# A change to a kernel

A Trainium2 kernel in Tile for eight cores. Each change is traced through the code before it is run; then its result is given, and at the end why.

## The inputs

From the reference program:

~~~python
kernel_name = 'mk_seq_preln_d1_jaxref_r8_d16aee'
_drawn_inputs = setup_float32
def setup_float32(seed: int=0):
    np.random.seed(seed)
    _w = jnp.asarray
    def _L0_attn_setup():
        import jax, jax.numpy as jnp
        import numpy as np
        LN_EPS = 1e-05
        def _phi(x):
            return jax.nn.elu(x) + 1.0
        key = jax.random.key(0)
        ks = jax.random.split(key, 5)
        B, N, D = (4, 1024, 128)
        s = 1.0 / np.sqrt(D)
        return {'H': jax.random.normal(ks[0], (B, N, D), dtype=jnp.float32), 'W_qkv': jax.random.normal(ks[1], (3 * D, D), dtype=jnp.float32) * s, 'b_qkv': jax.random.normal(ks[2], (3 * D,), dtype=jnp.float32) * 0.01, 'W_proj': jax.random.normal(ks[3], (D, D), dtype=jnp.float32) * s, 'b_proj': jax.random.normal(ks[4], (D,), dtype=jnp.float32) * 0.01, 'gamma': jnp.ones((D,), dtype=jnp.float32), 'beta': jnp.zeros((D,), dtype=jnp.float32)}
    _L0_attn_in = _L0_attn_setup()
    def _L0_ffn_setup():
        import jax, jax.numpy as jnp
        import numpy as np
        D_MODEL = 128
        HIDDEN = 512
        N_EXPERTS = 8
        TOP_K = 2
        key = jax.random.key(0)
        k_x, k_r, k_w1, k_w2 = jax.random.split(key, 4)
        x = jax.random.normal(k_x, (2, 128, D_MODEL), dtype=jnp.float32)
        Wr = jax.random.normal(k_r, (D_MODEL, N_EXPERTS), dtype=jnp.float32) * 0.02
        W1 = jax.random.normal(k_w1, (N_EXPERTS, D_MODEL, HIDDEN), dtype=jnp.float32) * 0.02
        W2 = jax.random.normal(k_w2, (N_EXPERTS, HIDDEN, D_MODEL), dtype=jnp.float32) * 0.02
        return {'x': x, 'Wr': Wr, 'W1': W1, 'W2': W2}
    _L0_ffn_in = _L0_ffn_setup()
    _d = {'L0_attn_H': _L0_attn_in['H'], 'L0_attn_W_qkv': _L0_attn_in['W_qkv'], 'L0_attn_b_qkv': _L0_attn_in['b_qkv'], 'L0_attn_W_proj': _L0_attn_in['W_proj'], 'L0_attn_b_proj': _L0_attn_in['b_proj'], 'L0_attn_gamma': _L0_attn_in['gamma'], 'L0_attn_beta': _L0_attn_in['beta'], 'L0_ffn_Wr': _L0_ffn_in['Wr'], 'L0_ffn_W1': _L0_ffn_in['W1'], 'L0_ffn_W2': _L0_ffn_in['W2']}
    _x0 = _d['L0_attn_H']
    _d['L0_attn_H'] = jax.random.normal(jax.random.fold_in(jax.random.key(0), 1), (16, 256, 128), dtype=_x0.dtype)
    del _x0
    return _d
def setup_float32(seed=0):
    import zlib
    import numpy as np
    out = dict(_drawn_inputs(seed))
    spreads = {'L0_attn_gamma': (1.0, 0.2), 'L0_attn_beta': (0.0, 0.1)}
    factors = {'L0_ffn_Wr': 4.756, 'L0_ffn_W1': 4.547, 'L0_ffn_W2': 4.492}
    for name, (base, spread) in spreads.items():
        noise = np.random.default_rng([zlib.crc32(name.encode()), seed]).standard_normal(out[name].shape)
        drawn = base * np.exp(spread * noise) if base else spread * noise
        out[name] = jnp.asarray(drawn.astype(out[name].dtype))
    for name, factor in factors.items():
        out[name] = (out[name] * factor).astype(out[name].dtype)
    return out
def setup_inputs():
    return {k: jnp.asarray(v).astype(jnp.bfloat16) for k, v in setup_float32(0).items()}
~~~

## The kernel

This version passes the check below.

~~~python
import numpy as np
import ml_dtypes
import concourse.tile as tile
import concourse.bass as bass
from concourse import mybir
from concourse.libnrt import PhysicalAddress, get_dma_mask_from_physical, logical_to_physical_core_id
BF = mybir.dt.bfloat16
F32 = mybir.dt.float32
F16 = mybir.dt.float16
I32 = mybir.dt.int32
ALU = mybir.AluOpType
ACT = mybir.ActivationFunctionType
AX = mybir.AxisListType
ET = mybir.EngineType
GROUP = [list(range(8))]
NS = 960
BIG = 12582912.0
def input_shard_spec():
    return {"L0_attn_H": (("core_a", "core_b", "hbm"), None, None)}
def _consts():
    p = np.arange(128)
    ident = np.eye(128)
    cen = ident - 1.0 / 128
    ltri = p[:, None] < p[None, :]
    h_row = p // 8
    h_col = (p // 8 % 4) * 4 + p // 32
    m = h_row[:, None] == h_col[None]
    e = np.arange(8)
    ehx = np.tile(np.concatenate([np.tile(e / 2.0, 4), -0.25 * np.ones(8)])[None], (128, 1))
    cb = np.concatenate([ident, cen, m, ltri, ehx], 1).astype(ml_dtypes.bfloat16)
    sel = np.zeros((128, 128))
    sel[p, p // 64 * 64 + p % 2 * 32 + p % 64 // 2] = 1
    sel = sel.astype(ml_dtypes.bfloat16)
    mha = (p // 8 % 4)[:, None] == np.arange(4)[None]
    slot = p[:, None] + 128 * np.arange(8)[None]
    k = np.arange(7)
    row = np.concatenate([
        64 + 64 * e,
        [0], np.full(8, -BIG - 1),
        (k[:, None] + 6 - e[None]).ravel(),
    ])
    cf = np.concatenate([mha, slot, np.tile(row[None], (128, 1))], 1).astype(np.float32)
    return cb, sel, cf
def kernel(tc, ins, outs):
    nc = tc.nc
    H, Wqkv, bqkv = ins["L0_attn_H"], ins["L0_attn_W_qkv"], ins["L0_attn_b_qkv"]
    Wp, bp = ins["L0_attn_W_proj"], ins["L0_attn_b_proj"]
    gamma, beta = ins["L0_attn_gamma"], ins["L0_attn_beta"]
    Wr, W1, W2 = ins["L0_ffn_Wr"], ins["L0_ffn_W1"], ins["L0_ffn_W2"]
    out = outs[0]
    V, S, G, PE = nc.vector, nc.scalar, nc.gpsimd, nc.tensor
    cb_np, sel_np, cf_np = _consts()
    cbd = nc.inline_tensor(cb_np, name="cbd")
    seld = nc.inline_tensor(sel_np, name="seld")
    cfd = nc.inline_tensor(cf_np, name="cfd")
    with (
        tc.sbuf_pool(name="sb", bufs=1) as sb,
        tc.manual_schedule(engines={ET.PE, ET.SP, ET.Activation, ET.DVE, ET.Pool}),
    ):
        def T(shape, dt, name):
            return sb.tile(shape, dt, name=name)
        S.preload_act_table_set("natural_log_exp_and_others")
        h_sb = T([128, 4, 128], BF, "h_sb")
        for b in range(2):
            nc.sync.dma_start(out=h_sb[b * 64:(b + 1) * 64], in_=H[b].rearrange("(t r) d -> r t d", t=4))
        cb = T([128, 552], BF, "cb")
        nc.sync.dma_start(out=cb[:], in_=cbd[:, :])
        wq_sb = T([128, 3, 128], BF, "wq_sb")
        nc.sync.dma_start(out=wq_sb[:], in_=Wqkv[:, :].rearrange("(s p) c -> p s c", p=128))
        wp_sb = T([128, 128], BF, "wp_sb")
        nc.sync.dma_start(out=wp_sb[:], in_=Wp[:, :])
        wr_sb = T([128, 8], BF, "wr_sb")
        nc.sync.dma_start(out=wr_sb[:], in_=Wr[:, :])
        ga_c = T([128, 1], BF, "ga_c")
        nc.sync.dma_start(out=ga_c[:], in_=gamma[:, None])
        cf = T([128, 85], F32, "cf")
        nc.sync.dma_start(out=cf[:], in_=cfd[:, :])
        be_b = T([128, 128], BF, "be_b")
        nc.sync.dma_start(out=be_b[:], in_=beta[None, :].to_broadcast([128, 128]))
        bp_c = T([128, 1], BF, "bp_c")
        nc.sync.dma_start(out=bp_c[:], in_=bp[:, None])
        be_c = T([128, 1], BF, "be_c")
        nc.sync.dma_start(out=be_c[:], in_=beta[:, None])
        ga_b = T([128, 128], BF, "ga_b")
        nc.sync.dma_start(out=ga_b[:], in_=gamma[None, :].to_broadcast([128, 128]))
        wall = T([128, 2, 8, 512], BF, "wall")
        wo = T([128, 7, 2, 512], BF, "wo")
        sel = T([128, 2, 2, 32], BF, "sel")
        for e in range(8):
            nc.sync.dma_start(out=wall[:, 0, e], in_=W1[e])
        nc.sync.dma_start(out=sel[:], in_=seld[:, :].rearrange("p (a b c) -> p a b c", a=2, b=2))
        for e in range(0, 8, 2):
            nc.sync.dma_start(out=wall[:, 1, e:e + 2].rearrange("p e (c d) -> p (e c) d", c=4), in_=W2[e:e + 2].rearrange("e (c p) d -> p (e c) d", p=128))
        bqz = T([128, 384], BF, "bqz")
        V.memset(bqz[:], 0.0)
        zw = T([128, 512], BF, "zw")
        V.memset(zw[:], 0.0)
        V.memset(bqz[0:2, 0:256], 1.0)
        onesq = T([128, 128], BF, "onesq")
        V.memset(onesq[:], 1.0)
        ones16 = T([128, 128], F16, "ones16")
        V.memset(ones16[:], 1.0)
        vx = T([128, 4, 132], BF, "vx")
        V.memset(vx[:, :, 128:132], 1.0)
        lg = T([128, 4, 9], F32, "lg")
        V.memset(lg[:], -3e38)
        rst = T([128, 4, 9], F32, "rst")
        V.memset(rst[:], 0.0)
        V.memset(rst[:, :, 0:1], -3e38)
        eps = T([128, 1], F32, "eps")
        V.memset(eps[:], 1e-5)
        mone = T([128, 1], F32, "mone")
        V.memset(mone[:], -1.0)
        mo = T([128, 9], F32, "mo")
        V.memset(mo[:], 7.0)
        xg = T([128, 1024], BF, "xg")
        xz = T([128, 4, 128], BF, "xz")
        ysl = T([128, 8, 128], BF, "ysl")
        V.memset(ysl[64:128, 7], 0.0)
        every = [T([128, 8, 256], BF, f"every{a}") for a in range(2)]
        G.dma_start(out=bqz[0:1, 256:384].rearrange("o (hb ha v) -> o hb ha v", hb=4, ha=4),
                    in_=bqkv[256:384].rearrange("(ha hb v) -> hb ha v", hb=4, ha=4)[None])
        G.dma_start(out=bqz[0:1, 0:256], in_=bqkv[None, 0:256])
        ioi = T([128, NS], I32, "ioi")
        G.iota(ioi[:], pattern=[[1, NS]], base=0, channel_multiplier=0)
        iof = T([128, NS], F16, "iof")
        G.tensor_copy(iof[:], ioi[:])
        ident, cen, mask, ltri, ehx = cb[:, 0:128], cb[:, 128:256], cb[:, 256:384], cb[:, 384:512], cb[:, 512:552]
        mha, slot = cf[:, 0:4], cf[:, 4:12]
        thr8, soff, k56 = cf[:, 12:20], cf[:, 20:29], cf[:, 29:85].rearrange("p (k e) -> p k e", k=7)
        with tc.psum_pool(name="ps", bufs=1) as ps:
            def warm(n, tag, cols=256):
                wm = ps.tile([128, 512], F32, name=f"wm{nc.next_id()}", tag=tag)
                for _ in range(n):
                    PE.matmul(wm[:, 0:cols], lhsT=zw[:, 0:128], rhs=zw[:, 0:cols], start=True, stop=True)
            warm(13, "b1")
            HT_ps = ps.tile([128, 512], BF, name="HT_ps", tag="b2")
            for t in range(4):
                PE.transpose(HT_ps[:, t * 128:(t + 1) * 128], h_sb[:, t], ident)
            k_ps = [ps.tile([128, 2, 128], F32, name=f"k_ps{i}", tag=f"b{6 + i}") for i in range(2)]
            for i in range(2):
                PE.matmul(k_ps[i][:], lhsT=onesq[:], rhs=bqz[:, 128:256].unsqueeze(1).to_broadcast([128, 2, 128]), start=True, stop=False)
            wT_ps = ps.tile([128, 384], BF, name="wT_ps", tag="b1")
            for s in range(3):
                PE.transpose(wT_ps[:, s * 128:(s + 1) * 128], wq_sb[:, s], ident)
            wpz = T([128, 4, 128], BF, "wpz")
            wpv = wp_sb[:].rearrange("e (it ig i2 v) -> e it i2 ig v", it=2, ig=4, i2=2)
            def expand(eng, k):
                o, i = wpz[:, k].rearrange("p (a b c) -> p a b c", a=4, b=4), wpv[:, k // 2, k % 2].unsqueeze(2).to_broadcast([128, 4, 4, 8])
                eng.tensor_copy(o, i)
            st1 = T([128, 4, 6], F32, "st1")
            mv1 = T([128, 4, 2], F32, "mv1")
            r1 = T([128, 4], F32, "r1")
            xn = T([128, 4, 128], BF, "xn")
            for i in range(2):
                sl = slice(2 * i, 2 * i + 2)
                for t in (2 * i, 2 * i + 1):
                    V.bn_stats(st1[:, t], h_sb[:, t])
                for t in (2 * i, 2 * i + 1):
                    V.bn_aggr(mv1[:, t], st1[:, t])
                S.activation(r1[:, sl], mv1[:, sl, 1], ACT.Ln, bias=eps[:])
                S.activation(r1[:, sl], r1[:, sl], ACT.Exp, scale=-0.5)
            for k in range(4):
                expand(G, k)
            HT = T([128, 512], BF, "HT")
            for t in range(4):
                V.tensor_scalar(xn[:, t], h_sb[:, t], mv1[:, t, 0:1], r1[:, t:t + 1], op0=ALU.subtract, op1=ALU.mult)
            wT = T([128, 384], BF, "wT")
            S.copy(wT[:, 0:256], wT_ps[:, 0:256])
            S.copy(
                wT[:, 256:384].rearrange("p (hb ha v) -> p ha hb v", hb=4, ha=4),
                wT_ps[:, 256:384].rearrange("p (ha hb v) -> p ha hb v", hb=4, ha=4),
            )
            wc_ps = ps.tile([128, 8], F32, name="wc_ps", tag="b4")
            PE.matmul(wc_ps[:], lhsT=cen, rhs=wr_sb[:], start=True, stop=True)
            wrc = T([128, 8], F32, "wrc")
            S.copy(wrc[:], wc_ps[:])
            wz1_ps = ps.tile([128, 4, 128], F32, name="wz1_ps", tag="b0")
            wzb = T([128, 4, 128], BF, "wzb")
            gaf = T([128, 1], F32, "gaf")
            G.tensor_copy(gaf[:], ga_c[:])
            gm9 = T([128, 9], F32, "gm9")
            G.tensor_scalar(gm9[:, 8:9], gaf[:], 1.0 / 128, None, op0=ALU.mult)
            G.tensor_scalar(gm9[:, 0:8], wrc[:], gaf[:], None, op0=ALU.mult)
            gmb = T([128, 9], BF, "gmb")
            G.tensor_copy(gmb[:], gm9[:])
            gml = T([128, 9], BF, "gml")
            G.tensor_tensor(gml[:], gm9[:], gmb[:], op=ALU.subtract)
            wrh = T([128, 8], BF, "wrh")
            G.tensor_copy(wrh[:], wrc[:])
            wrl = T([128, 8], BF, "wrl")
            G.tensor_tensor(wrl[:], wrc[:], wrh[:], op=ALU.subtract)
            q1 = T([128, 4], F32, "q1")
            G.tensor_scalar(q1[:], r1[:], 1.0, None, op0=ALU.add)
            xT_ps = [ps.tile([128, 256], BF, name=f"xT_ps{i}", tag=f"b{5 - i}") for i in range(2)]
            xT = T([128, 512], BF, "xT")
            for t in range(2):
                PE.transpose(xT_ps[0][:, t * 128:(t + 1) * 128], xn[:, t], ident)
            for k in range(4):
                PE.matmul(wz1_ps[:, k], lhsT=wpz[:, k], rhs=cen, start=True, stop=True)
            for t in range(2):
                PE.transpose(xT_ps[1][:, t * 128:(t + 1) * 128], xn[:, 2 + t], ident)
            S.copy(xT[:, 0:256], xT_ps[0][:])
            V.tensor_copy(xT[:, 256:512], xT_ps[1][:])
            S.copy(wzb[:], wz1_ps[:])
            ek = T([128, 4, 128], BF, "ek")
            kk = T([128, 4, 128], BF, "kk")
            for t in range(4):
                PE.matmul(k_ps[t // 2][:, t % 2], lhsT=xT[:, t * 128:(t + 1) * 128], rhs=wT[:, 128:256], start=False, stop=t % 2 == 1)
            xv = xT[:].rearrange("p (t b r i) -> p b i t r", t=4, b=2, r=4)
            q_ps = [ps.tile([128, 256], F32, name=f"q_ps{b}", tag=f"b{1 - b}") for b in range(2)]
            for b in range(2):
                PE.matmul(q_ps[b][:], lhsT=bqz[:, 0:128], rhs=onesq[:].unsqueeze(1).to_broadcast([128, 2, 128]), start=True, stop=False)
                PE.matmul(q_ps[b][:], lhsT=wT[:, 0:128], rhs=xv[:, b], start=False, stop=True)
            R_ps = ps.tile([128, 9], F32, name="R_ps", tag="b4")
            PE.matmul(R_ps[:], lhsT=cen, rhs=gmb[:], start=True, stop=False)
            PE.matmul(R_ps[:], lhsT=cen, rhs=gml[:], start=False, stop=True)
            Rf = T([128, 9], F32, "Rf")
            Rb = T([128, 9], BF, "Rb")
            Rl = T([128, 9], BF, "Rl")
            v_ps = ps.tile([128, 4, 128], F32, name="v_ps", tag="b3")
            PE.matmul(v_ps[:], lhsT=onesq[:], rhs=bqz[:, 256:384].unsqueeze(1).to_broadcast([128, 4, 128]), start=True, stop=False)
            for t in range(4):
                PE.matmul(v_ps[:, t], lhsT=xT[:, t * 128:(t + 1) * 128], rhs=wT[:, 256:384], start=False, stop=t == 3)
            bsum = T([128, 1], F32, "bsum")
            V.tensor_reduce(bsum[:], be_b[:], axis=AX.X, op=ALU.add)
            wz1 = T([128, 4, 4, 128], BF, "wz1")
            wz3 = T([128, 4, 2, 4, 9], BF, "wz3")
            def masked(dst, src, ha):
                V.tensor_scalar(dst[:, ha], src, mha[:, ha:ha + 1], None, op0=ALU.mult)
            masked(wz1, wzb[:], 2)
            eqq = T([128, 512], BF, "eqq")
            qT = T([128, 512], BF, "qT")
            for i in range(2):
                sl = slice(2 * i, 2 * i + 2)
                S.activation(ek[:, sl], k_ps[i][:], ACT.Exp, bias=mone[:])
                V.scalar_tensor_tensor(kk[:, sl], k_ps[i][:], 1.0, ek[:, sl], op0=ALU.max, op1=ALU.min)
            for b in range(2):
                sl = slice(b * 256, b * 256 + 256)
                S.activation(eqq[:, sl], q_ps[b][:], ACT.Exp, bias=mone[:])
            S.copy(vx[:, :, 0:128], v_ps[:])
            S.copy(Rf[:], R_ps[:])
            S.copy(Rb[:], R_ps[:])
            S.copy(HT[:], HT_ps[:])
            g_ps = [ps.tile([128, 132], F32, name=f"g_ps{b}", tag=f"b{5 - b}") for b in range(2)]
            k1_ps = [ps.tile([128, 1], F32, name=f"k1_ps{b}", tag=f"b{6 + b}") for b in range(2)]
            for t in range(4):
                for b in range(2):
                    PE.matmul(k1_ps[b][:], lhsT=kk[b * 64:(b + 1) * 64, t], rhs=vx[b * 64:(b + 1) * 64, t, 128:129], start=t == 0, stop=t == 3)
            mhab = T([128, 4], BF, "mhab")
            G.tensor_copy(mhab[:], mha)
            G.tensor_tensor(wz1[:, 0], wzb[:], mhab[:, 0:1].unsqueeze(2).to_broadcast([128, 4, 128]), op=ALU.mult)
            kden = T([128, 2, 128], BF, "kden")
            kvbd = T([128, 2, 128], BF, "kvbd")
            for b in range(2):
                sl = slice(b * 256, b * 256 + 256)
                V.scalar_tensor_tensor(qT[:, sl], q_ps[b][:], 1.0, eqq[:, sl], op0=ALU.max, op1=ALU.min)
                V.tensor_scalar(kden[:, b], mask, k1_ps[b][:], None, op0=ALU.mult)
            D_ps = ps.tile([128, 2, 2, 2, 4, 16], F32, name="D_ps", tag="b6")
            U_ps = ps.tile([128, 2, 2, 2, 4, 16], F32, name="U_ps", tag="b7")
            qv = qT[:].rearrange("p (b it ig i2 j) -> p b ig it i2 j", b=2, it=2, ig=4, i2=2)
            def heads(dst, w_, b):
                for hb in range(4):
                    for ig in range(4):
                        PE.matmul(dst[ig * 32:ig * 32 + 32, :, :, b, hb, :], lhsT=w_[:, b, hb * 32:hb * 32 + 32], rhs=qv[:, b, ig],
                                  start=True, stop=True)
            heads(D_ps, kden, 0)
            for t in range(4):
                for b in range(2):
                    PE.matmul(g_ps[b][:, 0:128], lhsT=kk[b * 64:(b + 1) * 64, t], rhs=vx[b * 64:(b + 1) * 64, t, 0:128], start=t == 0, stop=t == 3)
            heads(D_ps, kden, 1)
            G.tensor_tensor(Rl[:], Rf[:], Rb[:], op=ALU.subtract)
            mix = ps.tile([128, 76], F32, name="mix", tag="b1")
            wz3_ps, lb_ps = mix[:, 0:36].rearrange("p (k c) -> p k c", k=4), mix[:, 36:76].rearrange("p (k c) -> p k c", k=5)
            for k in range(4):
                PE.matmul(wz3_ps[:, k], lhsT=wpz[:, k], rhs=Rb[:], start=True, stop=False)
                PE.matmul(wz3_ps[:, k], lhsT=wpz[:, k], rhs=Rl[:], start=False, stop=True)
            for t in range(4):
                for n, r in enumerate((wrh, wrl)):
                    PE.matmul(lb_ps[:, t], lhsT=HT[:, t * 128:(t + 1) * 128], rhs=r[:], start=n == 0, stop=n == 1)
            for n, r in enumerate((wrh, wrl)):
                PE.matmul(lb_ps[:, 4], lhsT=be_c[:].to_broadcast([128, 128]), rhs=r[:], start=n == 0, stop=n == 1)
            for b in range(2):
                V.tensor_tensor(kvbd[:, b], g_ps[b][:, 0:128], mask, op=ALU.mult)
            Dh = D_ps[:].rearrange("p it i2 b hb j -> p it (i2 b hb j)")
            Uh = U_ps[:].rearrange("p it i2 b hb j -> p it (i2 b hb j)")
            rinv = T([128, 2, 256], F32, "rinv")
            oT = T([128, 4, 128], BF, "oT")
            for it in range(2):
                S.activation(rinv[:, it], Dh[:, it], ACT.Ln)
            for it in range(2):
                S.activation(rinv[:, it], rinv[:, it], ACT.Exp, scale=-1.0)
            for b in range(2):
                heads(U_ps, kvbd, b)
            P1 = [ps.tile([128, 2, 128], F32, name=f"P1{i}", tag=f"b{4 * i}") for i in range(2)]
            bpl = bp_c[:].to_broadcast([128, 128])
            for i in range(2):
                PE.matmul(P1[i][:], lhsT=bpl, rhs=cen.unsqueeze(1).to_broadcast([128, 2, 128]), start=True, stop=False)
            lgb = T([128, 4, 8], F32, "lgb")
            wz3b = T([128, 2, 36], BF, "wz3b")
            masked(wz1, wzb[:], 3)
            masked(wz1, wzb[:], 1)
            V.tensor_copy(wz3b[:, 0], mix[:, 0:36])
            V.tensor_tensor(lgb[:], lb_ps[:, 0:4], q1[:].unsqueeze(2).to_broadcast([128, 4, 8]), op=ALU.mult)
            V.tensor_tensor(wz3b[:, 1], mix[:, 0:36], wz3b[:, 0], op=ALU.subtract)
            for it in range(2):
                V.scalar_tensor_tensor(oT[:, 2 * it:2 * it + 2].rearrange("p a b -> p (a b)"), rinv[:, it], 1e6, Uh[:, it], op0=ALU.min, op1=ALU.mult)
            V.tensor_tensor(lgb[:], lgb[:], lb_ps[:, 4].unsqueeze(1).to_broadcast([128, 4, 8]), op=ALU.add)
            for ha in range(4):
                S.activation(wz3[:, ha].rearrange("p l k c -> p (l k c)"), wz3b[:].rearrange("p l c -> p (l c)"), ACT.Copy, scale=mha[:, ha:ha + 1])
            base = T([128, 4, 128], F32, "base")
            G.tensor_tensor(base[:], h_sb[:], mv1[:, :, 0:1].to_broadcast([128, 4, 128]), op=ALU.subtract)
            G.tensor_tensor(base[:], base[:], q1[:].unsqueeze(2).to_broadcast([128, 4, 128]), op=ALU.mult)
            bmean = T([128, 1], F32, "bmean")
            G.tensor_scalar(bmean[:], bsum[:], 1.0 / 128, None, op0=ALU.mult)
            bcen = T([128, 128], F32, "bcen")
            G.tensor_scalar(bcen[:], be_b[:], bmean[:], None, op0=ALU.subtract)
            G.tensor_tensor(base[:], base[:], bcen[:].unsqueeze(1).to_broadcast([128, 4, 128]), op=ALU.add)
            mub = T([128, 4], F32, "mub")
            G.tensor_scalar(mub[:], mv1[:, :, 0], bmean[:], None, op0=ALU.add)
            P3 = ps.tile([128, 4, 9], F32, name="P3", tag="b3")
            for n, r in enumerate((Rb[:], Rl[:])):
                PE.matmul(P3[:], lhsT=bpl, rhs=r.unsqueeze(1).to_broadcast([128, 4, 9]), start=n == 0, stop=False)
            for ks, i in (((0, 1), 1), ((0, 1), 0), ((2, 3), 1), ((2, 3), 0)):
                for k in ks:
                    PE.matmul(P1[i][:], lhsT=oT[:, k], rhs=wz1[:, 2 * i:2 * i + 2, k], start=False, stop=k == 3)
            st2 = T([128, 2, 6], F32, "st2")
            mv2 = T([128, 4, 2], F32, "mv2")
            junk = T([128, 4, 129], BF, "junk")
            r2 = T([128, 4], F32, "r2")
            g1 = T([128, 4, 128], F32, "g1")
            for t in range(2):
                V.bn_stats(st2[:, t], P1[1][:, t])
            for t in range(2):
                V.bn_aggr(mv2[:, 2 + t], st2[:, t])
            warm(2, "b5")
            for hl in range(2):
                for k in range(4):
                    PE.matmul(P3[:], lhsT=oT[:, k], rhs=wz3[:, :, hl, k], start=False, stop=hl == 1 and k == 3)
            for t in range(2):
                S.activation(junk[:, t, 0:128], P1[0][:, t], ACT.Square, scale=128 ** -0.5, accum_out=mv2[:, t, 1:2])
            S.activation(r2[:], mv2[:, :, 1], ACT.Ln, bias=eps[:])
            S.activation(r2[:], r2[:], ACT.Exp, scale=-0.5)
            def gammas(i):
                V.tensor_tensor(g1[:, 2 * i:2 * i + 2], P1[i][:], ga_b[:].unsqueeze(1).to_broadcast([128, 2, 128]), op=ALU.mult)
            gammas(1)
            gammas(0)
            lgv = lg[:, :, 1:9]
            V.tensor_tensor(lgv, P3[:, :, 0:8], r2[:].unsqueeze(2).to_broadcast([128, 4, 8]), op=ALU.mult)
            mu = T([128, 4], F32, "mu")
            V.tensor_tensor(mu[:], P3[:, :, 8], r2[:], op=ALU.mult)
            V.tensor_tensor(lgv, lgv, lgb[:], op=ALU.add)
            seen = T([128, 4, 9], F32, "seen")
            V.tensor_tensor_scan(seen[:].rearrange("p a b -> p (a b)"), rst[:].rearrange("p a b -> p (a b)"), lg[:].rearrange("p a b -> p (a b)"), 0.0, op0=ALU.add, op1=ALU.max)
            m1 = seen[:, :, 8]
            eq = T([128, 4, 9], F32, "eq")
            V.tensor_tensor(eq[:], seen[:], m1.unsqueeze(2).to_broadcast([128, 4, 9]), op=ALU.is_equal)
            oh = T([128, 4, 8], BF, "oh")
            V.tensor_tensor(oh[:], eq[:, :, 1:9], eq[:, :, 0:8], op=ALU.subtract)
            t1 = T([128, 2, 128], F32, "t1")
            xs = T([128, 4, 128], F32, "xs")
            xm = T([128, 4, 128], F32, "xm")
            xc = T([128, 4, 128], BF, "xc")
            ss3 = T([128, 4], F32, "ss3")
            r3 = T([128, 4], F32, "r3")
            me = T([128, 4], F32, "me")
            for t in (2, 3):
                S.activation(t1[:, t - 2], g1[:, t], ACT.Copy, scale=r2[:, t:t + 1])
                G.tensor_tensor(xs[:, t], t1[:, t - 2], base[:, t], op=ALU.add)
            for t in (0, 1):
                V.scalar_tensor_tensor(xs[:, t], g1[:, t], r2[:, t:t + 1], base[:, t], op0=ALU.mult, op1=ALU.add)
            G.tensor_tensor(me[:], mu[:], mu[:], op=ALU.mult)
            G.tensor_tensor(xm[:, 2], xs[:, 2], mu[:, 2:3].to_broadcast([128, 128]), op=ALU.subtract)
            for t in (2, 3, 0, 1):
                S.activation(junk[:, t, 0:128], xs[:, t], ACT.Square, scale=128 ** -0.5, accum_out=ss3[:, t:t + 1])
            G.tensor_tensor(ss3[:], ss3[:], me[:], op=ALU.subtract)
            G.tensor_tensor(xm[:, 0:2], xs[:, 0:2], mu[:, 0:2].unsqueeze(2).to_broadcast([128, 2, 128]), op=ALU.subtract)
            S.activation(r3[:], ss3[:], ACT.Ln, bias=eps[:])
            S.activation(r3[:], r3[:], ACT.Exp, scale=-0.5)
            S.activation(xc[:, 2], xm[:, 2], ACT.Copy, scale=r3[:, 2:3])
            G.tensor_tensor(xc[:, 0:2], xm[:, 0:2], r3[:, 0:2].unsqueeze(2).to_broadcast([128, 2, 128]), op=ALU.mult)
            S.preload_act_table_set("gelu_and_others")
        with tc.psum_pool(name="fps", bufs=1, reuse_waits="tile") as fp:
            def warm(n, tag, cols=256):
                wm = fp.tile([128, 512], F32, name=f"wm{nc.next_id()}", tag=tag)
                for _ in range(n):
                    PE.matmul(wm[:, 0:cols], lhsT=zw[:, 0:128], rhs=zw[:, 0:cols], start=True, stop=True)
            warm(8, "rk")
            rk = fp.tile([128, 5, 8], F32, name="rk", tag="rk")
            PE.matmul(rk[:].rearrange("p a b -> p (a b)"), lhsT=onesq[:], rhs=ehx, start=True, stop=False)
            for u in range(4):
                PE.matmul(rk[:, u + 1:5], lhsT=onesq[:], rhs=oh[:, u].unsqueeze(1).to_broadcast([128, 4 - u, 8]), start=False, stop=False)
            PE.matmul(rk[:, 0:4], lhsT=ltri, rhs=oh[:], start=False, stop=True)
            warm(8, "pr")
            V.tensor_scalar(mo[:, 1:9], rk[:, 4], 0.9985 / 64, BIG, op0=ALU.mult, op1=ALU.add)
            ge = T([128, 4, 8], F32, "ge")
            V.tensor_tensor(ge[:], rk[:, 0:4], thr8.unsqueeze(1).to_broadcast([128, 4, 8]), op=ALU.is_ge)
            cum = T([128, 9], F32, "cum")
            V.tensor_tensor_scan(cum[:], soff, mo[:], 0.0, op0=ALU.add, op1=ALU.add)
            V.tensor_tensor(ge[:], ge[:], oh[:], op=ALU.mult)
            ro = T([128, 4, 16], F32, "ro")
            V.tensor_tensor(ro[:, :, 0:8], rk[:, 0:4], oh[:], op=ALU.mult)
            V.scalar_tensor_tensor(ro[:, :, 8:16], cum[:, 0:8].unsqueeze(1).to_broadcast([128, 4, 8]), 64.0, ge[:], op0=ALU.mult, op1=ALU.mult)
            le = T([128, 7, 8], F32, "le")
            V.tensor_tensor(le[:], cum[:, 1:9].unsqueeze(1).to_broadcast([128, 7, 8]), k56, op=ALU.is_le)
            pos = T([128, 4], F32, "pos")
            V.tensor_reduce(pos[:], ro[:], axis=AX.X, op=ALU.add)
            eoff = T([128, 7], F32, "eoff")
            V.tensor_reduce(eoff[:], le[:], axis=AX.X, op=ALU.add)
            eoi = T([128, 7], I32, "eoi")
            V.tensor_scalar(eoi[:], eoff[:], 7.0, None, op0=ALU.min)
            dg = T([128, 4, 128], F16, "dg")
            for t in range(2):
                G.tensor_tensor(dg[:, t], ident, pos[:, t:t + 1].to_broadcast([128, 128]), op=ALU.mult)
            for k in (0, 2, 1, 4, 3, 6, 5):
                if k in (2, 4, 6):
                    reg = nc.sync.value_load(eoi[0:1, k:k + 1], min_val=0, max_val=7)
                    nc.sync.dma_start(out=wo[:, k].unsqueeze(2), in_=wall[:, :, bass.ds(reg, 1)])
                else:
                    reg = G.value_load(eoi[0:1, k:k + 1], min_val=0, max_val=7)
                    G.tensor_copy(wo[:, k].unsqueeze(2), wall[:, :, bass.ds(reg, 1)])
            G.tensor_tensor(xz[:], xs[:], mub[:].unsqueeze(2).to_broadcast([128, 4, 128]), op=ALU.add)
            P_ = [T([128, NS], BF, f"P{t}") for t in range(4)]
            part = (slice(0, 256), slice(256, 512), slice(512, NS))
            xg_ps = [fp.tile([128, p_.stop - p_.start], F32, name=f"xg_ps{i}", tag=("x0", "x1", "y0")[i]) for i, p_ in enumerate(part)]
            def w(layer, tl, c):
                return wall[:, layer, tl, c * 128:c * 128 + 128] if tl < 8 else wo[:, tl - 8, layer, c * 128:c * 128 + 128]
            h_ps, hT = {}, {}
            def layer1(pr):
                n = 2 if pr < 7 else 1
                h_ps[pr] = fp.tile([128, 4, 128], F32, name=f"h_ps{pr}", tag="h", bufs=2)
                hT[pr] = T([128, 4, 128], BF, f"hT{pr}")
                for q in range(n):
                    for c in range(4):
                        PE.matmul(h_ps[pr][:, c, q * 64:q * 64 + 64], lhsT=w(0, 2 * pr + q, c), rhs=xg[:, pr * 128 + q * 64:pr * 128 + q * 64 + 64], start=True, stop=True)
                S.activation(hT[pr][:, :, 0:64 * n], h_ps[pr][:, :, 0:64 * n], ACT.Gelu)
            def layer2(pr0):
                y_ps = fp.tile([128, 2, 128], F32, name=f"y_ps{pr0}", tag=f"x{pr0 // 2 % 2}")
                for i, pr in enumerate((pr0, pr0 + 1)):
                    n = 2 if pr < 7 else 1
                    for c in range(4):
                        for q in range(n):
                            PE.matmul(y_ps[q * 64:q * 64 + 64, i], lhsT=hT[pr][:, c, q * 64:q * 64 + 64], rhs=w(1, 2 * pr + q, c), start=c == 0, stop=c == 3)
                if pr0 < 6:
                    V.tensor_copy(ysl[:, pr0:pr0 + 2], y_ps[:])
                else:
                    V.tensor_copy(ysl[:, 6], y_ps[:, 0])
                    V.tensor_copy(ysl[0:64, 7], y_ps[0:64, 1])
            def scatter(i):
                for t in (2, 3, 0, 1):
                    V.tensor_scalar(P_[t][:, part[i]], iof[:, part[i]], pos[:, t:t + 1], None, op0=ALU.is_equal)
            def gather(i, eng):
                for n, t in enumerate((2, 0, 1, 3)):
                    PE.matmul(xg_ps[i][:], lhsT=xc[:, t], rhs=P_[t][:, part[i]], start=n == 0, stop=n == 3)
                (eng.copy if eng is S else eng.tensor_copy)(xg[:, part[i]], xg_ps[i][:])
            PT = [T([128, 512], BF, f"PT{s}") for s in range(8)]
            def perm(pr):
                V.tensor_scalar(PT[pr][:], prow[:], slot[:, pr:pr + 1], None, op0=ALU.is_equal)
            def unsort(pr, halves=(0, 1)):
                for a in halves:
                    for s in range(2):
                        PE.matmul(out_ps[2 * a + s][:], lhsT=PT[pr][:, a * 256 + s:a * 256 + 256:2], rhs=ysl[:, pr], start=pr == 0, stop=pr == 7)
            scatter(0)
            V.tensor_scalar(xc[:, 3], xs[:, 3], mu[:, 3:4], r3[:, 3:4], op0=ALU.subtract, op1=ALU.mult)
            scatter(1)
            gather(0, V)
            gather(1, S)
            layer1(0)
            layer1(1)
            for t in (2, 3):
                V.tensor_scalar(dg[:, t], ident, pos[:, t:t + 1], None, op0=ALU.mult)
            scatter(2)
            pr_ps = fp.tile([128, 2, 4, 64], F32, name="pr_ps", tag="pr")
            prow = T([128, 512], F16, "prow")
            for t in range(4):
                PE.matmul(pr_ps[:, :, t, :], lhsT=ones16[:], rhs=dg[:, t], start=True, stop=True)
            lg2 = T([128, 4, 8], F32, "lg2")
            V.scalar_tensor_tensor(lg2[:], oh[:], -1e30, lgv, op0=ALU.mult, op1=ALU.add)
            m2 = T([128, 4], F32, "m2")
            V.tensor_reduce(m2[:], lg2[:], axis=AX.X, op=ALU.max)
            z = T([128, 4], F32, "z")
            V.tensor_tensor(z[:], m1, m2[:], op=ALU.subtract)
            V.tensor_tensor(z[:], z[:], r3[:], op=ALU.mult)
            gather(2, V)
            S.copy(prow[:], pr_ps[:].rearrange("p b t r -> p (b t r)"))
            zb = T([128, 4], BF, "zb")
            zp = T([128, 4], F32, "zp")
            X = T([128, 4, 128], F32, "X")
            layer1(2)
            layer1(3)
            perm(0)
            perm(1)
            layer2(0)
            layer1(4)
            layer1(5)
            S.activation(z[:], z[:], ACT.Tanh, scale=0.5)
            perm(2)
            perm(3)
            layer2(2)
            V.tensor_scalar(zb[:], z[:], 0.5, 0.5, op0=ALU.mult, op1=ALU.add)
            out_ps = [fp.tile([128, 128], F32, name=f"out_ps{t}", tag=g) for t, g in enumerate(("rk", "pr", "sp", "y0"))]
            unsort(0, (0,))
            unsort(1, (0,))
            perm(4)
            perm(5)
            layer1(6)
            layer1(7)
            unsort(2, (0,))
            unsort(3, (0,))
            layer2(4)
            perm(6)
            perm(7)
            zp_ps = fp.tile([128, 4], F32, name="zp_ps", tag="h", bufs=2)
            X_ps = fp.tile([128, 4, 128], F32, name="X_ps", tag="h", bufs=2)
            for k in range(4):
                for t in range(4):
                    PE.matmul(X_ps[t * 32:t * 32 + 32, k], lhsT=sel[:, k // 2, k % 2], rhs=xz[:, t], start=True, stop=True)
            for k in range(4):
                for t in range(4):
                    PE.matmul(zp_ps[t * 32:t * 32 + 32, k:k + 1], lhsT=sel[:, k // 2, k % 2], rhs=zb[:, t:t + 1], start=True, stop=True)
            S.copy(X[:], X_ps[:])
            S.copy(zp[:], zp_ps[:])
            layer2(6)
            for pr in (4, 5):
                unsort(pr, (0,))
            for pr in range(3):
                unsort(pr, (1,))
            for pr in (6, 7):
                unsort(pr, (0,))
            for pr in range(3, 8):
                unsort(pr, (1,))
            res = [T([128, 2, 128], BF, f"res{a}") for a in range(2)]
            for k in range(4):
                V.scalar_tensor_tensor(res[k // 2][:, k % 2], out_ps[k][:], zp[:, k:k + 1], X[:, k], op0=ALU.mult, op1=ALU.add)
            pieces = [(0, slice(0, 64)), (0, slice(64, 128)), (1, slice(0, 128))]
            with tc.collective(replica_groups=GROUP, shared_outs=[e[:] for e in every], sems=3) as cc:
                for arm in tc.SwitchCoreId([ET.Pool], n=256):
                    rank = arm.logical % 8
                    me = arm.pa.phys
                    route = []
                    for r in range(8):
                        src = logical_to_physical_core_id(arm.logical - rank + r, arm.node_id_4, trn_type="TRN2")
                        dst = logical_to_physical_core_id(arm.logical - rank, arm.node_id_4, trn_type="TRN2")
                        route.append((src, dst, get_dma_mask_from_physical(src, dst)))
                    src, dst, mask = route[rank]
                    assert src == me, (src, me)
                    to = PhysicalAddress.from_phys(dst, node_id=arm.node_id_4)
                    for k, (b, rows) in enumerate(pieces):
                        cc.remote_dma(every[b][rows, rank], res[b][rows].rearrange("p s d -> p (s d)"), remote_sem=cc.sems[k],
                                      pid=to.pnc, routing_id=to.rid, dma_engine_mask=mask)
                    if rank == 0:
                        for k, (b, rows) in enumerate(pieces):
                            cc.wait_inc(cc.sems[k], sum(bin(m).count("1") for _, _, m in route), acquire=[every[b][rows]])
            ov = out.rearrange("(r b) (y s) d -> b y r (s d)", r=8, b=2, s=2)
            with tc.If(nc.partition_id() == 0):
                for k, (b, rows) in enumerate(pieces):
                    (nc.scalar if k % 2 else nc.sync).dma_start(out=ov[b, rows], in_=every[b][rows])
~~~

## The check

Each version is built for the chip and then run in the instruction-level simulator with its race detector on. The run must end, and the outputs must be finite and agree with the reference within bounds. A version can fail by a data race, a semaphore race, a deadlock, NaN or inf, wrong values, a read of memory that it has not written, or a refusal by the build. The simulator fills memory that was never written with NaN and refuses most reads of bytes that still belong to an earlier tile. Tile gives a tile its slot at its first write; tiles of one tag take their slots in the order in which the code first writes them, while other ready work may be reordered; a deadlock over slots is found when the kernel is built. The race detector takes semaphore waits and drains, with what follows from them, as order. Queue order serves between TensorE's matmuls and transposes, except in the row-tile case below; on another engine it does not order a compute instruction's write after an earlier compute instruction's read, whatever the distance. It also counts as data races, when nothing orders them, two engines on one PSUM bank and 32-partition quadrant, reads included; two matmuls from different row tiles of one tiling mode into one bank and quadrant; and two Pool instructions in which different Q7 cores both read or both write the same 16 partitions, the cores being counted from each operand's start partition. A wait on an engine's compute instruction covers its earlier compute instructions. Most reads of SBUF or PSUM bytes last written under another tensor's name are refused, padding included.

## Change 1, to the kernel above

~~~diff
--- before.py
+++ after.py
@@ -86,8 +86,8 @@
         wall = T([128, 2, 8, 512], BF, "wall")
         wo = T([128, 7, 2, 512], BF, "wo")
         sel = T([128, 2, 2, 32], BF, "sel")
-        for e in range(8):
-            nc.sync.dma_start(out=wall[:, 0, e], in_=W1[e])
+        for e in range(0, 8, 2):
+            nc.sync.dma_start(out=wall[:, 0, e:e + 2], in_=W1[e:e + 2].rearrange("e p c -> p e c"))
         nc.sync.dma_start(out=sel[:], in_=seld[:, :].rearrange("p (a b c) -> p a b c", a=2, b=2))
         for e in range(0, 8, 2):
             nc.sync.dma_start(out=wall[:, 1, e:e + 2].rearrange("p e (c d) -> p (e c) d", c=4), in_=W2[e:e + 2].rearrange("e (c p) d -> p (e c) d", p=128))
@@ -270,6 +270,21 @@
                     PE.matmul(g_ps[b][:, 0:128], lhsT=kk[b * 64:(b + 1) * 64, t], rhs=vx[b * 64:(b + 1) * 64, t, 0:128], start=t == 0, stop=t == 3)
             heads(D_ps, kden, 1)
             G.tensor_tensor(Rl[:], Rf[:], Rb[:], op=ALU.subtract)
+            Dh = D_ps[:].rearrange("p it i2 b hb j -> p it (i2 b hb j)")
+            Uh = U_ps[:].rearrange("p it i2 b hb j -> p it (i2 b hb j)")
+            rinv = T([128, 2, 256], F32, "rinv")
+            oT = T([128, 4, 128], BF, "oT")
+            for ha in (3, 1):
+                S.activation(wz1[:, ha], wzb[:], ACT.Copy, scale=mha[:, ha:ha + 1])
+            for it in range(2):
+                V.reciprocal(rinv[:, it], Dh[:, it])
+            P1 = [ps.tile([128, 2, 128], F32, name="P11", tag="b4")] + [ps.tile([128, 1, 128], F32, name=f"P10{t}", tag=f"b{5 * t}") for t in range(2)]
+            P1 = [(P1[1], [0]), (P1[2], [1]), (P1[0], [2, 3])]
+            bpl = bp_c[:].to_broadcast([128, 128])
+            for d, ts in P1:
+                PE.matmul(d[:], lhsT=bpl, rhs=cen.unsqueeze(1).to_broadcast([128, len(ts), 128]), start=True, stop=False)
+            for b in range(2):
+                heads(U_ps, kvbd, b)
             mix = ps.tile([128, 76], F32, name="mix", tag="b1")
             wz3_ps, lb_ps = mix[:, 0:36].rearrange("p (k c) -> p k c", k=4), mix[:, 36:76].rearrange("p (k c) -> p k c", k=5)
             for k in range(4):
@@ -282,32 +297,16 @@
                 PE.matmul(lb_ps[:, 4], lhsT=be_c[:].to_broadcast([128, 128]), rhs=r[:], start=n == 0, stop=n == 1)
             for b in range(2):
                 V.tensor_tensor(kvbd[:, b], g_ps[b][:, 0:128], mask, op=ALU.mult)
-            Dh = D_ps[:].rearrange("p it i2 b hb j -> p it (i2 b hb j)")
-            Uh = U_ps[:].rearrange("p it i2 b hb j -> p it (i2 b hb j)")
-            rinv = T([128, 2, 256], F32, "rinv")
-            oT = T([128, 4, 128], BF, "oT")
-            for it in range(2):
-                S.activation(rinv[:, it], Dh[:, it], ACT.Ln)
-            for it in range(2):
-                S.activation(rinv[:, it], rinv[:, it], ACT.Exp, scale=-1.0)
-            for b in range(2):
-                heads(U_ps, kvbd, b)
-            P1 = [ps.tile([128, 2, 128], F32, name=f"P1{i}", tag=f"b{4 * i}") for i in range(2)]
-            bpl = bp_c[:].to_broadcast([128, 128])
-            for i in range(2):
-                PE.matmul(P1[i][:], lhsT=bpl, rhs=cen.unsqueeze(1).to_broadcast([128, 2, 128]), start=True, stop=False)
             lgb = T([128, 4, 8], F32, "lgb")
             wz3b = T([128, 2, 36], BF, "wz3b")
-            masked(wz1, wzb[:], 3)
-            masked(wz1, wzb[:], 1)
+            for it in range(2):
+                V.scalar_tensor_tensor(oT[:, 2 * it:2 * it + 2].rearrange("p a b -> p (a b)"), rinv[:, it], 1e6, Uh[:, it], op0=ALU.min, op1=ALU.mult)
             V.tensor_copy(wz3b[:, 0], mix[:, 0:36])
             V.tensor_tensor(lgb[:], lb_ps[:, 0:4], q1[:].unsqueeze(2).to_broadcast([128, 4, 8]), op=ALU.mult)
             V.tensor_tensor(wz3b[:, 1], mix[:, 0:36], wz3b[:, 0], op=ALU.subtract)
-            for it in range(2):
-                V.scalar_tensor_tensor(oT[:, 2 * it:2 * it + 2].rearrange("p a b -> p (a b)"), rinv[:, it], 1e6, Uh[:, it], op0=ALU.min, op1=ALU.mult)
             V.tensor_tensor(lgb[:], lgb[:], lb_ps[:, 4].unsqueeze(1).to_broadcast([128, 4, 8]), op=ALU.add)
-            for ha in range(4):
-                S.activation(wz3[:, ha].rearrange("p l k c -> p (l k c)"), wz3b[:].rearrange("p l c -> p (l c)"), ACT.Copy, scale=mha[:, ha:ha + 1])
+            V.tensor_tensor(wz3[:].rearrange("p a l k c -> p a (l k c)"), wz3b[:].rearrange("p l c -> p (l c)").unsqueeze(1).to_broadcast([128, 4, 72]),
+                            mhab[:].unsqueeze(2).to_broadcast([128, 4, 72]), op=ALU.mult)
             base = T([128, 4, 128], F32, "base")
             G.tensor_tensor(base[:], h_sb[:], mv1[:, :, 0:1].to_broadcast([128, 4, 128]), op=ALU.subtract)
             G.tensor_tensor(base[:], base[:], q1[:].unsqueeze(2).to_broadcast([128, 4, 128]), op=ALU.mult)
@@ -321,30 +320,30 @@
             P3 = ps.tile([128, 4, 9], F32, name="P3", tag="b3")
             for n, r in enumerate((Rb[:], Rl[:])):
                 PE.matmul(P3[:], lhsT=bpl, rhs=r.unsqueeze(1).to_broadcast([128, 4, 9]), start=n == 0, stop=False)
-            for ks, i in (((0, 1), 1), ((0, 1), 0), ((2, 3), 1), ((2, 3), 0)):
-                for k in ks:
-                    PE.matmul(P1[i][:], lhsT=oT[:, k], rhs=wz1[:, 2 * i:2 * i + 2, k], start=False, stop=k == 3)
+            for ks in ((0, 1), (2, 3)):
+                for i in (2, 0, 1):
+                    d, ts = P1[i]
+                    for k in ks:
+                        PE.matmul(d[:], lhsT=oT[:, k], rhs=wz1[:, ts[0]:ts[-1] + 1, k], start=False, stop=k == 3)
             st2 = T([128, 2, 6], F32, "st2")
             mv2 = T([128, 4, 2], F32, "mv2")
             junk = T([128, 4, 129], BF, "junk")
             r2 = T([128, 4], F32, "r2")
             g1 = T([128, 4, 128], F32, "g1")
             for t in range(2):
-                V.bn_stats(st2[:, t], P1[1][:, t])
+                V.bn_stats(st2[:, t], P1[2][0][:, t])
             for t in range(2):
                 V.bn_aggr(mv2[:, 2 + t], st2[:, t])
-            warm(2, "b5")
+            warm(2, "b2")
             for hl in range(2):
                 for k in range(4):
                     PE.matmul(P3[:], lhsT=oT[:, k], rhs=wz3[:, :, hl, k], start=False, stop=hl == 1 and k == 3)
             for t in range(2):
-                S.activation(junk[:, t, 0:128], P1[0][:, t], ACT.Square, scale=128 ** -0.5, accum_out=mv2[:, t, 1:2])
+                S.activation(junk[:, t, 0:128], P1[t][0][:, 0], ACT.Square, scale=128 ** -0.5, accum_out=mv2[:, t, 1:2])
             S.activation(r2[:], mv2[:, :, 1], ACT.Ln, bias=eps[:])
             S.activation(r2[:], r2[:], ACT.Exp, scale=-0.5)
-            def gammas(i):
-                V.tensor_tensor(g1[:, 2 * i:2 * i + 2], P1[i][:], ga_b[:].unsqueeze(1).to_broadcast([128, 2, 128]), op=ALU.mult)
-            gammas(1)
-            gammas(0)
+            for d, ts in (P1[2], P1[0], P1[1]):
+                V.tensor_tensor(g1[:, ts[0]:ts[-1] + 1], d[:], ga_b[:].unsqueeze(1).to_broadcast([128, len(ts), 128]), op=ALU.mult)
             lgv = lg[:, :, 1:9]
             V.tensor_tensor(lgv, P3[:, :, 0:8], r2[:].unsqueeze(2).to_broadcast([128, 4, 8]), op=ALU.mult)
             mu = T([128, 4], F32, "mu")
@@ -352,32 +351,33 @@
             V.tensor_tensor(lgv, lgv, lgb[:], op=ALU.add)
             seen = T([128, 4, 9], F32, "seen")
             V.tensor_tensor_scan(seen[:].rearrange("p a b -> p (a b)"), rst[:].rearrange("p a b -> p (a b)"), lg[:].rearrange("p a b -> p (a b)"), 0.0, op0=ALU.add, op1=ALU.max)
+            xs = T([128, 4, 128], F32, "xs")
+            V.scalar_tensor_tensor(xs[:, 3], g1[:, 3], r2[:, 3:4], base[:, 3], op0=ALU.mult, op1=ALU.add)
             m1 = seen[:, :, 8]
             eq = T([128, 4, 9], F32, "eq")
             V.tensor_tensor(eq[:], seen[:], m1.unsqueeze(2).to_broadcast([128, 4, 9]), op=ALU.is_equal)
             oh = T([128, 4, 8], BF, "oh")
             V.tensor_tensor(oh[:], eq[:, :, 1:9], eq[:, :, 0:8], op=ALU.subtract)
-            t1 = T([128, 2, 128], F32, "t1")
-            xs = T([128, 4, 128], F32, "xs")
+            t1 = T([128, 128], F32, "t1")
             xm = T([128, 4, 128], F32, "xm")
             xc = T([128, 4, 128], BF, "xc")
             ss3 = T([128, 4], F32, "ss3")
             r3 = T([128, 4], F32, "r3")
             me = T([128, 4], F32, "me")
-            for t in (2, 3):
-                S.activation(t1[:, t - 2], g1[:, t], ACT.Copy, scale=r2[:, t:t + 1])
-                G.tensor_tensor(xs[:, t], t1[:, t - 2], base[:, t], op=ALU.add)
+            S.activation(t1[:], g1[:, 2], ACT.Copy, scale=r2[:, 2:3])
+            G.tensor_tensor(xs[:, 2], t1[:], base[:, 2], op=ALU.add)
             for t in (0, 1):
                 V.scalar_tensor_tensor(xs[:, t], g1[:, t], r2[:, t:t + 1], base[:, t], op0=ALU.mult, op1=ALU.add)
             G.tensor_tensor(me[:], mu[:], mu[:], op=ALU.mult)
-            G.tensor_tensor(xm[:, 2], xs[:, 2], mu[:, 2:3].to_broadcast([128, 128]), op=ALU.subtract)
-            for t in (2, 3, 0, 1):
+            G.tensor_tensor(xm[:, 2:4], xs[:, 2:4], mu[:, 2:4].unsqueeze(2).to_broadcast([128, 2, 128]), op=ALU.subtract)
+            for t in (3, 2, 0, 1):
                 S.activation(junk[:, t, 0:128], xs[:, t], ACT.Square, scale=128 ** -0.5, accum_out=ss3[:, t:t + 1])
             G.tensor_tensor(ss3[:], ss3[:], me[:], op=ALU.subtract)
             G.tensor_tensor(xm[:, 0:2], xs[:, 0:2], mu[:, 0:2].unsqueeze(2).to_broadcast([128, 2, 128]), op=ALU.subtract)
             S.activation(r3[:], ss3[:], ACT.Ln, bias=eps[:])
             S.activation(r3[:], r3[:], ACT.Exp, scale=-0.5)
-            S.activation(xc[:, 2], xm[:, 2], ACT.Copy, scale=r3[:, 2:3])
+            for t in (2, 3):
+                S.activation(xc[:, t], xm[:, t], ACT.Copy, scale=r3[:, t:t + 1])
             G.tensor_tensor(xc[:, 0:2], xm[:, 0:2], r3[:, 0:2].unsqueeze(2).to_broadcast([128, 2, 128]), op=ALU.mult)
             S.preload_act_table_set("gelu_and_others")
         with tc.psum_pool(name="fps", bufs=1, reuse_waits="tile") as fp:
@@ -446,11 +446,11 @@
                 else:
                     V.tensor_copy(ysl[:, 6], y_ps[:, 0])
                     V.tensor_copy(ysl[0:64, 7], y_ps[0:64, 1])
-            def scatter(i):
-                for t in (2, 3, 0, 1):
+            def scatter(i, ts=(2, 3, 0, 1)):
+                for t in ts:
                     V.tensor_scalar(P_[t][:, part[i]], iof[:, part[i]], pos[:, t:t + 1], None, op0=ALU.is_equal)
             def gather(i, eng):
-                for n, t in enumerate((2, 0, 1, 3)):
+                for n, t in enumerate((2, 3, 0, 1)):
                     PE.matmul(xg_ps[i][:], lhsT=xc[:, t], rhs=P_[t][:, part[i]], start=n == 0, stop=n == 3)
                 (eng.copy if eng is S else eng.tensor_copy)(xg[:, part[i]], xg_ps[i][:])
             PT = [T([128, 512], BF, f"PT{s}") for s in range(8)]
@@ -461,9 +461,9 @@
                     for s in range(2):
                         PE.matmul(out_ps[2 * a + s][:], lhsT=PT[pr][:, a * 256 + s:a * 256 + 256:2], rhs=ysl[:, pr], start=pr == 0, stop=pr == 7)
             scatter(0)
-            V.tensor_scalar(xc[:, 3], xs[:, 3], mu[:, 3:4], r3[:, 3:4], op0=ALU.subtract, op1=ALU.mult)
-            scatter(1)
+            scatter(1, (2, 3))
             gather(0, V)
+            scatter(1, (0, 1))
             gather(1, S)
             layer1(0)
             layer1(1)
@@ -546,12 +546,15 @@
                     assert src == me, (src, me)
                     to = PhysicalAddress.from_phys(dst, node_id=arm.node_id_4)
                     for k, (b, rows) in enumerate(pieces):
-                        cc.remote_dma(every[b][rows, rank], res[b][rows].rearrange("p s d -> p (s d)"), remote_sem=cc.sems[k],
+                        n = 256 if rank else 16
+                        cc.remote_dma(every[b][rows, rank, 0:n], res[b][rows].rearrange("p s d -> p (s d)")[:, 0:n], remote_sem=cc.sems[k],
                                       pid=to.pnc, routing_id=to.rid, dma_engine_mask=mask)
                     if rank == 0:
                         for k, (b, rows) in enumerate(pieces):
                             cc.wait_inc(cc.sems[k], sum(bin(m).count("1") for _, _, m in route), acquire=[every[b][rows]])
             ov = out.rearrange("(r b) (y s) d -> b y r (s d)", r=8, b=2, s=2)
             with tc.If(nc.partition_id() == 0):
+                for b, eng in ((0, nc.sync), (1, nc.scalar)):
+                    eng.dma_start(out=ov[b, :, 0], in_=res[b][:].rearrange("p s d -> p (s d)"))
                 for k, (b, rows) in enumerate(pieces):
-                    (nc.scalar if k % 2 else nc.sync).dma_start(out=ov[b, rows], in_=every[b][rows])
+                    (nc.scalar if k % 2 else nc.sync).dma_start(out=ov[b, rows, 1:8], in_=every[b][rows, 1:8])
~~~

### Trace

1. Hunks in order.
 - W1 load: eight DMAs into `wall[:, 0, e]` become four over `wall[:, 0, e:e + 2]`.
 - After `Rl`: adds Dh/Uh/rinv/oT, ScalarE masks into `wz1[:, 3]` and `wz1[:, 1]`, `V.reciprocal`, the P1 tiles (P11 on b4, P100 on b0, P101 on b5), their seed matmuls, and `heads(U_ps, kvbd, b)`.
 - Next: removes the old copies of that block. The oT products move ahead of the wz3b ops, and wz3 becomes one VectorE multiply by `mhab`.
 - P1 accumulation: three tiles. The second `warm` moves to b2, and stats and gammas are indexed through `P1`.
 - LN tail: `xs[:, 3]` goes to VectorE, t1 shrinks, `xm[:, 2:4]` is one Pool op, and `xc[:, 3]` goes to ScalarE.
 - scatter/gather: order changes.
 - Collective: rank 0 sends 16 columns, and the output's slot 0 comes from `res`.

2. W1 load. `W1[e:e + 2].rearrange("e p c -> p e c")` has shape [128, 2, 512], and `wall[:, 0, e:e + 2]` is [128, 2, 512]. Trips e=0, 2, 4, 6 cover 0..7. The partition is dim 0 on the SBUF side, and the last dim is contiguous. This closes.

3. Masks of wz1. `S.activation(wz1[:, ha], wzb[:], ACT.Copy, scale=mha[:, ha:ha + 1])` for ha 3 and 1 reads wzb, which `S.copy(wzb[:], wz1_ps[:])` wrote earlier. mha is an fp32 slice of cf, loaded by DMA. Slots 0 (Pool) and 2 (VectorE) are still written above. All four are covered.

4. Reciprocal. `V.reciprocal(rinv[:, it], Dh[:, it])` reads D_ps (b6), written by `heads(D_ps, kden, 0)` and `heads(D_ps, kden, 1)`. Each half is [128, 256] fp32, with one PSUM input and an SBUF output. The values match exp(-ln D), and the later `min` with 1e6 stays. This closes.

5. Seeds of P1. The loop order after the rebinding `P1 = [(P1[1], [0]), (P1[2], [1]), (P1[0], [2, 3])]` is P100 (b0), P101 (b5), P11 (b4). The question is who holds those banks.
 - b0: wz1_ps, then q_ps[1] (`tag=f"b{1 - b}"`). The last reader of q_ps[1] is the `qT` op, written earlier, so b0 comes free.
 - b5: `g_ps` has `tag=f"b{5 - b}"`, so g_ps[0] is in b5 and g_ps[1] in b4.
 The readers of g_ps are in `V.tensor_tensor(kvbd[:, b], g_ps[b][:, 0:128], mask, op=ALU.mult)`. In the new text this line stands after the `mix` matmuls, hence after the P1 seeds. With `bufs=1`, P101's first write needs g_ps[0] released, and a release comes after all accessors of the tile. So the seed of P101 waits for `kvbd[:, 0]` to be computed. By itself this is a forward wait from TensorE to a later-written VectorE instruction, which could still be met.

6. Can that VectorE instruction run? Earlier on VectorE are the kden ops and the two reciprocals, which need only D_ps. D_ps's heads precede the seeds on TensorE, so VectorE reaches the kvbd line. Its inputs are g_ps (complete before `heads(D_ps, kden, 1)`) and the mask. Its output is kvbd.
 The accessors of kvbd written before this line are `for b in range(2): heads(U_ps, kvbd, b)`, moved above `mix`. `heads` takes `lhsT=w_[:, b, hb * 32:hb * 32 + 32]`, so it reads `kvbd[:, 0]` and then `kvbd[:, 1]`. In written order these are reads followed by a write, a write-after-read dependence: the kvbd write waits for those matmuls.

7. Where do those matmuls stand on TensorE? The manual schedule lists `ET.PE`, so TensorE keeps the written order: P100 seed, P101 seed, P11 seed, 16 U heads for b=0, 16 for b=1, then mix. The waits are then:
 - P101 seed (b5) waits for the release of g_ps[0], hence for VectorE `kvbd[:, 0]`;
 - VectorE `kvbd[:, 0]` waits for `heads(U_ps, kvbd, 0)`;
 - `heads(U_ps, kvbd, 0)` is behind the P101 seed on TensorE.
 This is a closed cycle. P11 on b4 with g_ps[1] and `kvbd[:, 1]` makes a second one.

8. Is there another write of kvbd that would make the U heads legal? kvbd is created by `kvbd = T([128, 2, 128], BF, "kvbd")` next to kden. The loop there writes only `qT` and `kden`, and no memset names kvbd. The old order was the kvbd multiply, then U heads, then seeds. In the new order the U heads also read bytes that nothing has written. That is a second fault of the same move, met only when TensorE gets past the seeds, which step 7 rules out.

9. wz3 multiply. `wz3b` flattened is 72 wide, broadcast to [128, 4, 72], and mhab [128, 4] is written on Pool. wz3 viewed as `p a (l k c)` is 4 x 72. The shapes agree, and all are bf16 in SBUF.

10. Accumulation and statistics. For i in (2, 0, 1), `wz1[:, ts[0]:ts[-1] + 1, k]` gives 2, 1, 1 rows, matching [128,2,128], [128,1,128], [128,1,128]. Stop is at k=3. `P1[2][0][:, t]` is t=2, 3, and mv2 gets 2+t. The Square of `P1[t][0][:, 0]` covers t=0, 1. `warm(2, "b2")` takes the bank of HT_ps, whose last reader is `S.copy(HT[:], HT_ps[:])`, written earlier. These close.

11. LN tail. `xs[:, 3]` is written by VectorE before the Pool `xm[:, 2:4]` and the ScalarE Square. `xs[:, 2]` comes from Pool via t1. `xc[:, 3]` from ScalarE is xm·r3, the same value as the removed VectorE op. gather(0) reads all four xc rows and P_ part 0, which scatter(0) wrote in full. gather(1) follows the second half of scatter(1).

12. Collective. Rank 0 sends 16 of 256 columns into its own slot 0 on the same mask, so the increment count is kept. The output takes rank 0's block from `res` into `ov[b, :, 0]` and slots 1..7 from `every[b][rows, 1:8]`. All 128 rows for b=0 and 1 are written, in disjoint places. The acquire over `every[b][rows]` is unread beyond column 16 of slot 0. No fault is found here.

13. Ranking. One move causes both faults: U heads above the kvbd multiply, with the P1 seeds in front of them on the g_ps banks. The slot cycle of step 7 is independent of timing and is met while slots are being given out, at the P101 seed. The unwritten read of kvbd lies behind it. The Trainium skill does not say how a builder treats a tile that is read first; such a check while tracing would report the unwritten read instead. From the printed lines the forecast is a deadlock found at build, with the unwritten read as the alternative.

Verdict before the run: it deadlocks (chance of passing: 2 in 100).

### Result

The version deadlocked.

~~~text
concourse.bass_interp.DeadlockException: Deadlock detected!
Tile P101_377 (needed by I-379, InstMatmult from kernel.py::285) is waiting for a slot of tag 'b5' of pool 'ps' (bufs=1); all of that tag's slots are held by g_ps0_305.
If the tiles on a line above must be live at the same time, raise bufs= for their tag or give some of them another tag.
Core 0, ins I-380, InstMatmult from kernel.py::285 deadlocked waiting for instruction I-379, InstMatmult from kernel.py::285 to start in instruction I-380
Core 0, ins I-381, InstMatmult from kernel.py::265 deadlocked waiting for instruction I-380, InstMatmult from kernel.py::285 to start in instruction I-381
Core 0, ins I-382, InstMatmult from kernel.py::265 deadlocked waiting for instruction I-381, InstMatmult from kernel.py::265 to start in instruction I-382
Core 0, ins I-383, InstMatmult from kernel.py::265 deadlocked waiting for instruction I-382, InstMatmult from kernel.py::265 to start in instruction I-383
Core 0, ins I-385, InstMatmult from kernel.py::265 deadlocked waiting for instruction I-383, InstMatmult from kernels/tile_own_3
~~~

## Trying a fix

Steps 5 to 8 found it: I-379 is the P101 seed at line 285, waiting for 'b5', held by g_ps0_305, whose reader is the late `kvbd` multiply; line 265 is the matmul in `heads`. The message is cut. Both multiplies must precede the seeds and U heads.

~~~diff
--- before.py
+++ after.py
@@ -271,4 +271,6 @@
             heads(D_ps, kden, 1)
             G.tensor_tensor(Rl[:], Rf[:], Rb[:], op=ALU.subtract)
+            for b in range(2):
+                V.tensor_tensor(kvbd[:, b], g_ps[b][:, 0:128], mask, op=ALU.mult)
             Dh = D_ps[:].rearrange("p it i2 b hb j -> p it (i2 b hb j)")
             Uh = U_ps[:].rearrange("p it i2 b hb j -> p it (i2 b hb j)")
@@ -296,6 +298,4 @@
             for n, r in enumerate((wrh, wrl)):
                 PE.matmul(lb_ps[:, 4], lhsT=be_c[:].to_broadcast([128, 128]), rhs=r[:], start=n == 0, stop=n == 1)
-            for b in range(2):
-                V.tensor_tensor(kvbd[:, b], g_ps[b][:, 0:128], mask, op=ALU.mult)
             lgb = T([128, 4, 8], F32, "lgb")
             wz3b = T([128, 2, 36], BF, "wz3b")
~~~

Both multiplies need only `g_ps`, filled before `heads(D_ps, kden, 1)`, and `mask`. Placed ahead of the seeds, they release b5 and b4 and fill `kvbd` before `heads(U_ps, kvbd, b)` reads it. No tile or byte is added. The other slots of `ps` still to be taken, b0, b1, b2, b3 and b7, have their last readers earlier in the text. The remaining risk is a hidden fault in the shortened rank-0 send or the split output writes, which the build never reached. Chance of passing: 85 in 100.

The patched version passed the check.

The run confirms that with both multiplies above the seeds and `heads(U_ps, kvbd, b)` the version passes; it was not run on a chip. "Both multiplies must precede the seeds" is too broad: the P100 seed is on b0 and needs no `kvbd`. The P101 and P11 seeds need the multiplies only through their slots, so by the waits of step 7 multiplies written between the seeds and the U heads would close no cycle either; that order was not run. The patch cures the fault for the check and gives up no part of the change. Just after the reciprocals would serve too; here the multiplies precede them on VectorE.

## Why change 1 failed

The rule, from the message and the code: a bufs=1 slot is not reused until its holder's accesses are done, and a write placed below a read of the same bytes waits for that read. In the original kernel the `kvbd` multiply stood above both the U heads and the P1 seeds, so the banks were freed and the operand filled first.

On a chip. The build stops while the instructions are being ordered, so no program exists and nothing reaches a chip.

The trace in hindsight. The forecast was right and for the real cause: step 7 decided it, from the slot holder in step 5 and the read-before-write order in step 6.

Step 12 is loosely worded where it says the acquire range is "unread beyond column 16 of slot 0": the output reads `every[b][rows, 1:8]`, so slots 1 to 7 are read and slot 0 is not read at all, its first 16 columns included. The conclusion there is unaffected, and the patched version passed with these lines as the change wrote them.

Step 13 left open whether an unwritten read would be reported first; the result settles that the slot deadlock is. The second fault of step 8 is absent from the patched version, where `kvbd` is written before the U heads read it.

To carry over. When a block of matmuls is moved up under bufs=1 PSUM tags, check that the writer of each operand is still above its reads, and that the last reader of each bank's earlier tile waits for nothing queued behind the first write of the tile that takes the bank.
